# A change to a kernel

A Trainium2 kernel in raw Bass for eight cores. Each change is traced through the code before it is run; then its result is given, and at the end why.

## The inputs

From the reference program:

~~~python
kernel_name = 'mk_recurrent_d2_jaxref_1024_9b3c95'
~~~

The reference program's inputs, by name, type and shape, before any split over the cores:

~~~text
L0_attn_x: float32 [8, 4096, 1024]
L0_attn_Wk: float32 [1024, 1024]
L0_attn_Wv: float32 [1024, 1024]
L0_attn_Wr: float32 [1024, 1024]
L0_attn_Wo: float32 [1024, 1024]
L0_attn_time_decay: float32 [1024]
L0_attn_time_first: float32 [1024]
L0_ffn_w_gate: int32 [3072, 1024]
L0_ffn_w_up: int32 [3072, 1024]
L0_ffn_w_down: int32 [1024, 3072]
L1_attn_guidance_trajectories: float32 [512, 1024]
L1_ffn_weight: float32 [1024, 1024]
~~~

## The kernel

This version passes the check below. Parts that the changes do not touch are left out, as marked.

~~~python
import contextlib
import numpy as np
import ml_dtypes
import concourse.bass as bass
import concourse.mybir as mybir
from concourse.bass_utils import run_bass_kernel_spmd
F32 = mybir.dt.float32
BF16 = mybir.dt.bfloat16
I32 = mybir.dt.int32
AF = mybir.ActivationFunctionType
ALU = mybir.AluOpType
AX = mybir.AxisListType.X
S, D, HID, G = 4096, 1024, 3072, 512
T = 512
NT = T // 128
NCH = S // T
DB = D // 128
HB = HID // 128
GB = G // 128
NU = 28
NR = 4
XO = 8
KVR_BANKS = (6, 7, 0, 1, 2, 3)
def _r(t, pat, **kw):
    return t.rearrange(pat, **kw)
def window_weights():
    W = 8
    def pw(s, k):
        if s - W + k < 0 or s < 1:
            return 0.0
        w = min(s, W)
        j = k - (W - w)
        return 0.1 + 0.9 * j / (w - 1) if w > 1 else 0.1
# ... lines 34 to 44 left out
def build_fused():
    nc = bass.Bass("TRN2", target_bir_lowering=False)
    def dram(name, shape, dt, kind="ExternalInput"):
        return nc.dram_tensor(name, shape, dt, kind=kind).ap()
# ... lines 49 to 54 left out
    tf_c = dram("tf_c", [128, DB], F32)
    guid_d = dram("guid", [G, D], F32)
    wlT_d = dram("wlT", [D, D], F32)
    ident_d = dram("ident", [128, 128], BF16)
    mcat_d = dram("mcat", [128, 256], F32)
    mfirst_d = dram("mfirst", [128, 128], F32)
    ones_d = dram("ones", [128, 128], F32)
    out_d = dram("out", [S, D], F32, "ExternalOutput")
    b_kvr = dram("b_kvr", [8, 128, 3072], BF16, "Internal")
    b_gu = dram("b_gu", [12, 128, 4096], BF16, "Internal")
    b_o = dram("b_o", [2, 128, 4096], BF16, "Internal")
    b_d = dram("b_d", [6, 128, 4096], BF16, "Internal")
    es = contextlib.ExitStack()
    sbt = lambda name, shape, dt: es.enter_context(nc.sbuf_tensor(name, shape, dt))
    ring = [sbt("ring%d" % i, [128, 4096], BF16) for i in range(NR)]
    xbuf = [sbt("xa", [128, NT, D], F32), sbt("xb", [128, NT, D], F32)]
    xn0T = sbt("xn0T", [128, DB, T], BF16)
    kc = [sbt("kc%d" % i, [128, T], BF16) for i in range(2)]
    kvs = sbt("kvs", [128, 8, T], BF16)
    trs = sbt("trs", [128, DB, T], BF16)
    zs = [sbt("zs%d" % i, [128, T], F32) for i in range(2)]
    wkv = [sbt("wkv%d" % i, [128, T], BF16) for i in range(2)]
    h_sb = sbt("h", [128, HB, T], BF16)
    sgt = [sbt("sgt%d" % i, [128, T], BF16) for i in range(2)]
    g0 = [sbt("g0_%d" % i, [128, T], BF16) for i in range(2)]
    t1 = [sbt("t1_%d" % i, [128, T], BF16) for i in range(2)]
    xnt = [sbt("xnt%d" % i, [128, D], BF16) for i in range(2)]
    xn1T = sbt("xn1T", [128, DB, XO + T], BF16)
    eT = sbt("eT", [128, DB, T], BF16)
    dif = sbt("dif", [128, 5, D], BF16)
# ... lines 85 to 104 left out
    mv1 = sbt("mv1", [128, NT, 2], F32)
    rstd0 = sbt("rstd0", [128, NT], F32)
    rstd1 = sbt("rstd1", [128, NT], F32)
# ... lines 108 to 118 left out
    rsum = sbt("rsum", [128, 3], F32)
    gn2 = sbt("gn2", [128, GB], F32)
    ginv = sbt("ginv", [128, GB], F32)
    aw = sbt("aw", [128, DB], F32)
    awsum = sbt("awsum", [128, 1], F32)
    scaleB = sbt("scaleB", [128, 1], F32)
    rscB = sbt("rscB", [128, 1], F32)
    stmp = sbt("stmp", [128, 1], F32)
    ps = es.enter_context(nc.psum_tensor("ps", [128, 8, 512], F32))
    pt = [es_bank for es_bank in (ps[:, 4, :].bitcast(BF16), ps[:, 5, :].bitcast(BF16))]
    names = ["ident", "consts", "wl_in0", "wl_in1", "gu_in", "xin00", "xin01", "xin02", "xin03", "xin10", "xin11", "xin12", "xin13",
             "cl0", "cl1", "cl2", "cl3", "ld0", "ld1", "ld2", "ld3", "wb0", "wb1", "wb2", "wb3", "st0", "st1",
             "x0_tp", "x1_tp", "e_tp", "k_mm", "v_mm", "r_mm", "gate_mm", "up_mm", "o_mm", "du_mm", "dn_mm",
             "den_mm", "dots_mm", "gw_mm", "num_mm", "f1_mm", "g_tp", "tot_mm",
             "apre", "k_ev", "th_ev", "x0_ev", "x1_ev", "m2_a", "w_a", "sg_a", "exp_a", "g1_a", "s_ev", "g0_a",
             "gsq_a", "abs_a", "gt_ev",
             "dpre", "bs0_d", "bn0_d", "ap0_d", "t1_d", "x1_d", "bs1_d", "bn1_d", "ap1_d", "col_d", "kv_d",
             "e_d", "dif_ev", "den_d", "mc_d", "rs_d", "mg_d", "gw_ev", "tg_d", "h_d", "scan_d", "wkv_d", "out_d",
             "gnrm_d", "asum_d", "scl_d", "wp_d", "wl_d",
             "ld_o", "ld_d3", "ld_d5", "ppre", "pstep", "r0_p", "r1_p", "mag_p", "st_p", "x2_p", "ginv_p", "x2_d"]
    q = {n: es.enter_context(nc.semaphore(n)) for n in names}
    xin = [[q["xin%d%d" % (b, j)] for j in range(NT)] for b in range(2)]
    cl = [q["cl%d" % i] for i in range(NR)]
    ld = [q["ld%d" % i] for i in range(NR)]
    wb = [q["wb%d" % i] for i in range(NR)]
    st = [q["st0"], q["st1"]]
    def unit_bf(u):
        if u < 8:
            return b_kvr[u], 3072
        if u < 20:
            return b_gu[u - 8], 4096
        if u in (20, 24):
            return b_o[(u - 20) // 4], 4096
        return b_d[u - 21 if u < 24 else u - 22], 4096
    def unit_in(u):
        if u < 8:
            return w_kvr[u]
        if u < 20:
            return w_gu[u - 8]
        if u in (20, 24):
            return w_o[(u - 20) // 4]
        return w_d[u - 21 if u < 24 else u - 22]
    BF_FROM = (2, 3, 4, 5)
    def wait_landed(e, c, u):
        s = u % NR
        if c < BF_FROM[s]:
            e.wait_ge(cl[s], 16 * (7 * c + u // NR + 1))
        else:
            e.wait_ge(ld[s], 16 * (7 * (c - BF_FROM[s]) + u // NR + 1))
    def wait_written_back(e, c, u):
        s = u % NR
        if c == BF_FROM[s] - 1 and u >= NR:
            e.wait_ge(wb[s], 16 * (u // NR))
        elif c == BF_FROM[s] and u < NR:
            e.wait_ge(wb[s], 16 * 7)
    def wait_consumed(e, n):
        c, u = n // NU, n % NU
        if u < 8:
            e.wait_ge(q["r_mm"], 8 * c + u + 1)
        elif u < 20:
            e.wait_ge(q["up_mm"], 24 * c + 2 * (u - 8) + 2)
        elif u == 20 or u == 24:
            e.wait_ge(q["o_mm"], 8 * c + u - 16)
        elif u == 23 or u == 27:
            e.wait_ge(q["dn_mm"], 8 * c + u - 19)
        else:
            e.wait_ge(q["du_mm"], 4 * c + (u - 20 if u < 24 else u - 22))
    LC = NCH - 1
    DOT_BANKS = (0, 1, 2, 3)
    NUM_BANKS = (4, 0, 4, 6)
    last_g1 = [_r(trs[:, 2 * i:2 * i + 2, :], "p a t -> p (a t)") for i in range(NT)]
    last_gwT = [gwT[:], h_sb[:, 0, :].rearrange("p (g t) -> p g t", g=GB)]
    onesb = _r(gwT[:], "p g t -> p (g t)").bitcast(F32)[:, 0:128]
    xn0_flat = _r(xn0T[:], "p b t -> p (b t)").bitcast(F32)
    last_tg = [tg[0][:], tg[1][:], xn0_flat[:, 0:D], xn0_flat[:, D:2 * D]]
    def xtile(c, j):
        return xbuf[c % 2][:, j, :]
    idle_x = _r(xbuf[(LC + 1) % 2][:], "p j d -> p (j d)").bitcast(BF16)
    last_home = {20: ring[0][:], 21: ring[1][:], 22: ring[2][:], 23: ring[3][:],
                 24: idle_x[:, 0:4096], 25: idle_x[:, 4096:8192], 26: ring[0][:], 27: _r(xn0T[:], "p b t -> p (b t)")}
    last_sem = {24: q["ld_o"], 25: q["ld_d3"], 27: q["ld_d5"]}
    def wait_last_landed(e, u):
        if u in last_sem:
            e.wait_ge(last_sem[u], 16)
        else:
            e.wait_ge(ld[0 if u == 26 else u % NR], 16 * (7 * (LC - BF_FROM[u % NR if u < 24 else 0]) + (7 if u == 26 else 6)))
# ... lines 205 to 210 left out
    def sp(e):
        def load_x(c, j):
            r0 = c * T + j * 128
            e.dma_start(out=xtile(c, j), in_=x_in[r0:r0 + 128, :]).then_inc(xin[c % 2][j], 16)
        def store(t):
            e.wait_ge(q["x2_p"], t + 1)
            e.dma_start(out=out_d[t * 128:(t + 1) * 128, :], in_=tg[t % 2][:]).then_inc(st[t % 2], 16)
        def write_back(c, u):
            if 0 <= c and c == BF_FROM[u % NR] - 1:
                dst, cols = unit_bf(u)
                wait_landed(e, c, u)
                e.dma_start(out=dst, in_=ring[u % NR][:, 0:cols]).then_inc(wb[u % NR], 16)
# ... lines 223 to 239 left out
        def load_last(u):
            src, _ = unit_bf(u)
            sem = last_sem[u] if u in last_sem else ld[0 if u == 26 else u % NR]
            e.dma_start(out=last_home[u], in_=src).then_inc(sem, 16)
# ... lines 244 to 269 left out
        load_last(27)
        e.wait_ge(q["o_mm"], 8 * LC + 4)
        load_last(26)
        for i in range(NT):
            t = 4 * (NCH - 1) + i
            e.wait_ge(q["x2_d"], i + 1)
            e.dma_start(out=out_d[t * 128:(t + 1) * 128, :], in_=last_tg[i]).then_inc(st[t % 2], 16)
        for b in range(2):
            e.wait_ge(st[b], 16 * 16)
    def pool(e):
        steps = [0]
        def fence(ins):
            ins.then_inc(q["pstep"], 1)
            steps[0] += 1
            e.wait_ge(q["pstep"], steps[0])
        def rsqrt(dst, v, n, done):
            y, a = py_[:, 0:n], pa_[:, 0:n]
            fence(e.tensor_tensor(y, v, mhalf[:, 0:n], ALU.pow))
            fence(e.tensor_tensor(a, y, y, ALU.mult))
            fence(e.tensor_tensor(a, a, v, ALU.mult))
            fence(e.tensor_scalar(a, a, -0.5, 1.5, ALU.mult, ALU.add))
            ins = e.tensor_tensor(dst, y, a, ALU.mult)
            if done is None:
                fence(ins)
            else:
                ins.then_inc(q[done], 1)
        def cast(c, u):
            s = u % NR
            if c >= min(NCH, BF_FROM[s]):
                return
            _, cols = unit_bf(u)
            wait_consumed(e, c * NU + u - NR)
            wait_written_back(e, c, u)
            e.dma_start(out=ring[s][:, 0:cols], in_=unit_in(u)).then_inc(cl[s], 16)
        def first_cast(u):
            e.dma_start(out=ring[u][:, 0:3072], in_=unit_in(u)).then_inc(cl[u], 16)
        def ln0_rstd(c, p):
            e.wait_ge(q["bn0_d"], 4 * c + 2 * p + 2)
            fence(e.tensor_scalar(pv_[:, 0:2], mv0[:, 2 * p:2 * p + 2, 1], 1e-5, None, ALU.add))
            rsqrt(rstd0[:, 2 * p:2 * p + 2], pv_[:, 0:2], 2, "r0_p")
        def ln1_rstd(c, p):
            e.wait_ge(q["bn1_d"], 4 * c + 2 * p + 2)
            fence(e.tensor_scalar(pv_[:, 0:2], mv1[:, 2 * p:2 * p + 2, 1], 1e-5, None, ALU.add))
            rsqrt(rstd1[:, 2 * p:2 * p + 2], pv_[:, 0:2], 2, "r1_p")
        def last_rstd(j):
            e.wait_ge(q["bn1_d"], 4 * LC + j + 1)
            fence(e.tensor_scalar(pv_[:, 0:1], mv1[:, j:j + 1, 1], 1e-5, None, ALU.add))
            rsqrt(rstd1[:, j:j + 1], pv_[:, 0:1], 1, "r1_p")
# ... lines 318 to 334 left out
        def window_stats(c):
            if c > 0:
                e.wait_ge(q["den_mm"], c)
                e.wait_ge(q["mg_d"], 4 * c)
                e.tensor_copy(w5[:, 0:1], w5[:, NT:NT + 1])
            e.wait_ge(q["m2_a"], 4 * (c + 1))
# ... lines 341 to 350 left out
        def last_add(c, i):
            t = 4 * c + i
            e.wait_ge(q["tg_d"], t + 1)
            e.tensor_tensor(tg[t % 2][:], tg[t % 2][:], xtile(c, i), ALU.add).then_inc(q["x2_p"], 1)
        def guidance_norms():
            e.wait_ge(q["gsq_a"], 4)
            fence(e.tensor_scalar(pv_[:], gn2[:], 1e-16, None, ALU.max))
            rsqrt(ginv[:], pv_[:], GB, "ginv_p")
# ... lines 359 to 388 left out
    def pe(e):
        def flip(bank, src, done):
            for b in range(DB):
                m = e.transpose(pt[bank][:, b * 128:(b + 1) * 128], src(b), identb[:])
            m.then_inc(q[done], 1)
        def x0_flip(c, j):
            e.wait_ge(q["ap0_d"], 4 * c + j + 1)
            if j >= 2:
                e.wait_ge(q["x0_ev"], 4 * c + j - 1)
            elif c == 1:
                e.wait_ge(q["scl_d"], 3)
                e.wait_ge(q["gt_ev"], 4)
            elif c > 1:
                e.wait_ge(q["gw_ev"], 4 * (c - 2) + j + 3)
            flip(j % 2, lambda b: xnt[j % 2][:, b * 128:(b + 1) * 128], "x0_tp")
        def x1_flip(c, j):
            e.wait_ge(q["ap1_d"], 4 * c + j + 1)
            if j >= 2:
                e.wait_ge(q["x1_ev"], 4 * c + j - 1)
            else:
                e.wait_ge(q["x0_ev"], 4 * (c + 1) + j + 3)
            flip(j % 2, lambda b: xnt[j % 2][:, b * 128:(b + 1) * 128], "x1_tp")
        def e_flip(c, j):
            e.wait_ge(q["e_d"], 4 * c + j + 1)
            if j >= 2:
                e.wait_ge(q["dif_ev"], 4 * c + j - 1)
            else:
                e.wait_ge(q["x1_ev"], 4 * c + j + 3)
            flip(j % 2, lambda b: eT[:, b, j * 128:(j + 1) * 128], "e_tp")
        def last_x1_flip(j):
            e.wait_ge(q["ap1_d"], 4 * LC + j + 1)
            if j > 0:
                e.wait_ge(q["x1_ev"], 4 * LC + j)
            else:
                e.wait_ge(q["gw_ev"], 4 * LC - 1)
            flip(0, lambda b: xnt[j % 2][:, b * 128:(b + 1) * 128], "x1_tp")
        def last_e_flip(j):
            e.wait_ge(q["e_d"], 4 * LC + j + 1)
            if j > 0:
                e.wait_ge(q["dif_ev"], 4 * LC + j)
            else:
                e.wait_ge(q["gw_ev"], 4 * LC)
            flip(1, lambda b: eT[:, b, j * 128:(j + 1) * 128], "e_tp")
        def last_den(p):
            e.wait_ge(q["w_a"], LC + 1 + p)
            if p == 0:
                e.wait_ge(q["g0_a"], 8 * LC + 6)
            else:
                e.wait_ge(q["gw_ev"], 4 * LC + 1)
            o = ps[:, 1 - p, 0:2]
            e.matmul(o, mcat[:, 0:128], w5[:, 1 + 2 * p:3 + 2 * p], start=True, stop=False)
            e.matmul(o, mcat[:, 128:256], w5[:, 2 * p:2 * p + 2], start=False, stop=True).then_inc(q["den_mm"], 1)
        def den(c):
            e.wait_ge(q["w_a"], c + 1)
            e.wait_ge(q["dif_ev"], 4 * c + 4)
            o = ps[:, 5, 0:NT]
            if c == 0:
                e.matmul(o[:, 0:1], mfirst[:], w5[:, 1:2], start=True, stop=True)
                e.matmul(o[:, 1:NT], mcat[:, 0:128], w5[:, 2:NT + 1], start=True, stop=False)
                m = e.matmul(o[:, 1:NT], mcat[:, 128:256], w5[:, 1:NT], start=False, stop=True)
            else:
                e.matmul(o, mcat[:, 0:128], w5[:, 1:NT + 1], start=True, stop=False)
                m = e.matmul(o, mcat[:, 128:256], w5[:, 0:NT], start=False, stop=True)
            m.then_inc(q["den_mm"], 1)
        def dots(c, i, bank):
            if c == LC and i == 0:
                e.wait_ge(q["e_d"], 4 * c + 1)
                e.wait_ge(q["g0_a"], 8 * c + 5)
            elif c == LC and i == 1:
                e.wait_ge(q["e_d"], 4 * c + 2)
                e.wait_ge(q["den_d"], 2 * c + 1)
            elif c == LC:
                e.wait_ge(q["e_d"], 4 * c + i + 1)
                e.wait_ge(q["g0_a"], 8 * c + 5 + i)
            elif i == 0:
                e.wait_ge(q["dif_ev"], 4 * c + 4)
            elif i == 1:
                e.wait_ge(q["den_d"], 2 * c + 1)
            else:
                e.wait_ge(q["gw_ev"], 4 * c + i - 1)
            for b in range(DB):
                m = e.matmul(ps[:, bank, :], eT[:, b, i * 128:(i + 1) * 128], guid_nT[:, b, :],
                             start=(b == 0), stop=(b == DB - 1))
            m.then_inc(q["dots_mm"], 1)
        def f1(c, i, bank):
            t = 4 * c + i
            if c == LC:
                if i > 0:
# ... lines 477 to 479 left out
            elif i > 0:
                e.wait_ge(q["tg_d"], t)
            else:
                e.wait_ge(q["k_ev"], 8 * (c + 1) + 7)
                e.wait_ge(q["kv_d"], 8 * (c + 1) + 7)
            if c == 0 and i == 0:
                e.wait_ge(q["wl_d"], 8)
            e.wait_ge(q["x1_ev"], t + 1)
            for b in range(DB):
                for h2 in range(2):
# ... lines 490 to 492 left out
        def gws(c, i, bank):
            t = 4 * c + i
            e.wait_ge(q["mg_d"], t + 1)
            for gi in range(GB):
                o = ps[:, bank, gi * 128:(gi + 1) * 128]
                m = e.matmul(o, exps[t % 3][:, gi * 128:(gi + 1) * 128], mg[t % 3][:, 0:128],
                             start=True, stop=(t == 0))
                if t > 0:
                    m = e.matmul(o, exps[(t - 1) % 3][:, gi * 128:(gi + 1) * 128],
                                 mg[(t - 1) % 3][:, 128:256], start=False, stop=True)
            m.then_inc(q["gw_mm"], 1)
        def num(c, i, bank):
# ... lines 505 to 507 left out
            elif i == 0:
                e.wait_ge(q["dif_ev"], 4 * c + 4)
                e.wait_ge(q["x1_ev"], 4 * c + 4)
            elif i == 1:
                e.wait_ge(q["den_d"], 2 * c + 3)
                e.wait_ge(q["gw_ev"], 4 * c + 2)
            elif i == 2:
                e.wait_ge(q["tg_d"], 4 * c + 1)
            else:
                e.wait_ge(q["g1_a"], 4 * c + 4)
            w = last_gwT[i % 2] if c == LC else gwT[:]
            e.wait_ge(q["mc_d"], t + 1)
            for h2 in range(2):
                e.matmul(ps[:, bank + h2, :], mc[t % 3][:, 0:128], dif[:, t % 5, h2 * 512:(h2 + 1) * 512],
                         start=True, stop=False)
            if t > 0:
                for h2 in range(2):
                    e.matmul(ps[0:32, bank + h2, :], mc[(t - 1) % 3][:, 128:160],
                             dif[:, (t - 1) % 5, h2 * 512:(h2 + 1) * 512], start=False, stop=False)
            e.wait_ge(q["gw_ev"], t + 1)
            for gi in range(GB):
                for h2 in range(2):
                    m = e.matmul(ps[:, bank + h2, :], w[:, gi, :], guidb[:, gi, h2 * 512:(h2 + 1) * 512],
                                 start=False, stop=(gi == GB - 1))
            m.then_inc(q["num_mm"], 1)
        def kvr(c):
            e.wait_ge(q["x0_ev"], 4 * c + 4)
            for eb in range(DB):
# ... lines 536 to 541 left out
                    elif c > 0 and n < 2:
                        e.wait_ge(q["s_ev"], 8 * c - 1 + n)
                    elif c > 0:
                        e.wait_ge(q["g0_a"], 8 * (c - 1) + 4 + n - 1)
                    for i in range(DB):
                        m = e.matmul(ps[:, KVR_BANKS[n % 6], :], wv[:, k, i, :], xn0T[:, i, :],
                                     start=(i == 0), stop=(i == DB - 1))
                    m.then_inc(q[done], 1)
                if c > 0:
                    if 1 <= eb < 3:
                        x1_flip(c - 1, 2 * eb - 2)
                        x1_flip(c - 1, 2 * eb - 1)
                    elif 3 <= eb < 5:
                        e_flip(c - 1, 2 * eb - 6)
                        e_flip(c - 1, 2 * eb - 5)
        def ug(c):
            for hb in range(HB):
                u = 8 + hb // 2
                if hb % 2 == 0:
                    wait_landed(e, c, u)
                wv = ring[u % NR][:].rearrange("p (b k i e) -> p b k i e", b=2, k=2, i=DB)
                for k, done, evicted in ((0, "gate_mm", "sg_a"), (1, "up_mm", "h_d")):
                    if hb >= 2:
                        e.wait_ge(q[evicted], 24 * c + hb - 1)
                    elif hb == 0 and k == 0:
                        e.wait_ge(q["th_ev"], 8 * c + 7)
                    elif hb == 0:
                        e.wait_ge(q["k_ev"], 8 * c + 8)
                    elif k == 0:
                        e.wait_ge(q["kv_d"], 8 * c + 8)
                    else:
                        e.wait_ge(q["th_ev"], 8 * c + 8)
                    for i in range(DB):
                        m = e.matmul(ps[:, (2 * hb + k) % 4, :], wv[:, hb % 2, k, i, :], xn0T[:, i, :],
                                     start=(i == 0), stop=(i == DB - 1))
                    m.then_inc(q[done], 1)
                if c > 0:
                    i, at = hb // 6, hb % 6
                    if hb == 0:
                        den(c - 1)
                    if at == 0:
                        dots(c - 1, i, 4 + i % 2)
                    elif at == 1:
                        f1(c - 1, i, 6)
                    elif at == 3:
                        gws(c - 1, i, 4 + i % 2)
                    elif at == 4:
                        num(c - 1, i, 6)
                else:
                    if 7 <= hb < 11:
                        gi = hb - 7
                        e.wait_ge(q["gnrm_d"], gi + 1)
                        if gi >= 2:
                            e.wait_ge(q["gt_ev"], gi - 1)
                        else:
                            e.wait_ge(q["x0_ev"], gi + 3)
                        flip(gi % 2, lambda b: xnt[gi % 2][:, b * 128:(b + 1) * 128], "g_tp")
                    elif hb == 22:
                        e.wait_ge(q["gt_ev"], 4)
                        e.wait_ge(q["consts"], 80)
                        e.wait_ge(q["asum_d"], 1)
                        e.matmul(ps[:, 4, 0:1], onesb, awsum[:], start=True, stop=True).then_inc(q["tot_mm"], 1)
        def od(c):
            for h2 in range(2):
                u = 20 + 4 * h2
                wait_landed(e, c, u)
                if h2 == 0:
                    e.wait_ge(q["out_d"], 8 * c + 8)
                wv = ring[u % NR][:].rearrange("p (i e) -> p i e", i=DB)
                for j in range(NT):
# ... lines 612 to 614 left out
                    elif c > 0:
                        e.wait_ge(q["tg_d"], 4 * c)
                    else:
                        e.wait_ge(q["kv_d"], 7)
                        e.wait_ge(q["k_ev"], 7)
                    for i in range(DB):
                        m = e.matmul(ps[:, 6 + j % 2, :], trs[:, i, j * 128:(j + 1) * 128], wv[:, i, :],
                                     start=(i == 0), stop=(i == DB - 1))
                    m.then_inc(q["o_mm"], 1)
                if h2 == 0:
                    e.wait_ge(q["h_d"], 24 * c + 24)
                elif c + 1 < NCH:
                    x0_flip(c + 1, 3)
                for v in range(3):
# ... lines 629 to 631 left out
                    for j in range(NT):
# ... lines 633 to 637 left out
                        if v == 2:
                            m.then_inc(q["dn_mm"], 1)
                        elif j == NT - 1:
                            m.then_inc(q["du_mm"], 1)
                    if h2 == 0 and c + 1 < NCH:
                        x0_flip(c + 1, v)
        def last_od():
            c = LC
            for h2 in range(2):
# ... lines 647 to 650 left out
                for j in range(NT):
                    if h2 == 1 or j >= 2:
                        e.wait_ge(q["s_ev"], 8 * c + 4 * h2 + j - 1)
                    else:
                        e.wait_ge(q["tg_d"], 4 * c)
                    for i in range(DB):
                        m = e.matmul(ps[:, 6 + j % 2, :], trs[:, i, j * 128:(j + 1) * 128], wv[:, i, :],
                                     start=(i == 0), stop=(i == DB - 1))
                    m.then_inc(q["o_mm"], 1)
            e.wait_ge(q["h_d"], 24 * c + 24)
            def down(j, h2, v):
                u = 21 + 4 * h2 + v
                if j == 0:
                    wait_last_landed(e, u)
                elif j >= 2 and v == 0:
                    e.wait_ge(q["g0_a"], 8 * c + 2 * (j - 2) + h2 + 1)
                wv = last_home[u].rearrange("p (b e) -> p b e", b=8)
                for b in range(8):
                    m = e.matmul(ps[:, 2 * (j % 2) + h2, :], h_sb[:, 8 * v + b, j * 128:(j + 1) * 128], wv[:, b, :],
                                 start=(v == 0 and b == 0), stop=(v == 2 and b == 7))
                if v == 2:
                    m.then_inc(q["dn_mm"], 1)
            for j in range(2):
                for h2 in range(2):
# ... lines 675 to 722 left out
    def dve(e):
        def ln0_stats(c, j):
            e.wait_ge(xin[c % 2][j], 16 * (c // 2 + 1))
            e.bn_stats(bst0[:, j, 0:6], xtile(c, j)[:, 0:512])
            e.bn_stats(bst0[:, j, 6:12], xtile(c, j)[:, 512:1024]).then_inc(q["bs0_d"], 1)
            e.wait_ge(q["bs0_d"], 4 * c + j + 1)
            e.bn_aggr(mv0[:, j, :], bst0[:, j, :]).then_inc(q["bn0_d"], 1)
        def ln0_apply(c, j):
            if j >= 2:
                e.wait_ge(q["x0_tp"], 4 * c + j - 1)
            elif c == 1:
                e.wait_ge(q["g_tp"], 4)
            elif c > 1:
                e.wait_ge(q["x1_tp"], 4 * (c - 2) + j + 3)
            e.wait_ge(q["r0_p"], 2 * c + j // 2 + 1)
            e.tensor_scalar(xnt[j % 2][:], xtile(c, j), mv0[:, j, 0:1], rstd0[:, j:j + 1],
                            ALU.subtract, ALU.mult).then_inc(q["ap0_d"], 1)
        def residual(c, h2, j):
            n = 8 * c + 4 * h2 + j
            half = slice(h2 * 512, (h2 + 1) * 512)
            e.wait_ge(q["g0_a"], n + 1)
            e.wait_ge(q["s_ev"], n + 1)
            e.tensor_tensor(t1[j % 2][:], kvs[:, 4 * h2 + j, :], g0[j % 2][:], ALU.mult).then_inc(q["t1_d"], 1)
            e.wait_ge(q["t1_d"], n + 1)
            e.tensor_tensor(xtile(c, j)[:, half], xtile(c, j)[:, half], t1[j % 2][:], ALU.add
                            ).then_inc(q["x1_d"], 1)
            e.wait_ge(q["x1_d"], n + 1)
            e.bn_stats(bst1[:, j, 6 * h2:6 * h2 + 6], xtile(c, j)[:, half]).then_inc(q["bs1_d"], 1)
            if h2 == 1:
                e.wait_ge(q["bs1_d"], n + 1)
                e.bn_aggr(mv1[:, j, :], bst1[:, j, :]).then_inc(q["bn1_d"], 1)
        def last_residual(j, h2):
            c = LC
            n = 8 * c + 2 * j + h2
            half = slice(h2 * 512, (h2 + 1) * 512)
            e.wait_ge(q["g0_a"], n + 1)
            e.wait_ge(q["s_ev"], 8 * c + 4 * h2 + j + 1)
            e.tensor_tensor(t1[h2][:], kvs[:, 4 * h2 + j, :], g0[h2][:], ALU.mult).then_inc(q["t1_d"], 1)
            e.wait_ge(q["t1_d"], n + 1)
            e.tensor_tensor(xtile(c, j)[:, half], xtile(c, j)[:, half], t1[h2][:], ALU.add).then_inc(q["x1_d"], 1)
            e.wait_ge(q["x1_d"], n + 1)
            e.bn_stats(bst1[:, j, 6 * h2:6 * h2 + 6], xtile(c, j)[:, half]).then_inc(q["bs1_d"], 1)
            if h2 == 1:
                e.wait_ge(q["bs1_d"], n + 1)
                e.bn_aggr(mv1[:, j, :], bst1[:, j, :]).then_inc(q["bn1_d"], 1)
        def ln1_apply(c, j):
            if j >= 2:
                e.wait_ge(q["x1_tp"], 4 * c + j - 1)
            elif c < LC:
                e.wait_ge(q["x0_tp"], 4 * (c + 1) + j + 3)
            if c < LC:
                e.wait_ge(q["r1_p"], 2 * c + j // 2 + 1)
            else:
                e.wait_ge(q["r1_p"], 2 * c + j + 1)
            e.tensor_scalar(xnt[j % 2][:], xtile(c, j), mv1[:, j, 0:1], rstd1[:, j:j + 1],
                            ALU.subtract, ALU.mult).then_inc(q["ap1_d"], 1)
        def diffs(c, j):
            e.wait_ge(q["x1_ev"], 4 * c + j + 1)
            a = XO + j * 128
            e.tensor_tensor(eT[:, :, j * 128:(j + 1) * 128], xn1T[:, :, a:a + 128], xn1T[:, :, a - 1:a + 127],
                            ALU.subtract).then_inc(q["e_d"], 1)
        def dif_evict(c, j):
            t = 4 * c + j
            e.wait_ge(q["e_tp"], t + 1)
            e.tensor_copy(dif[:, t % 5, :], pt[j % 2] if c < LC else pt[1]).then_inc(q["dif_ev"], 1)
        def kv(c, eb):
            e.wait_ge(q["k_ev"], 8 * c + eb + 1)
            e.wait_ge(q["v_mm"], 8 * c + eb + 1)
            e.tensor_tensor(kvs[:, eb, :], ps[:, KVR_BANKS[(3 * eb + 1) % 6], :], kc[eb % 2][:], ALU.mult
                            ).then_inc(q["kv_d"], 1)
        def recur(c, eb):
            n = 8 * c + eb
            z = zs[eb % 2]
            e.wait_ge(q["kv_d"], n + 1)
            e.tensor_tensor_scan(z[:], dec[:, eb:eb + 1].broadcast_to([128, T]), kvs[:, eb, :],
                                 zcarry[:, eb:eb + 1], ALU.mult, ALU.add).then_inc(q["scan_d"], 1)
            e.wait_ge(q["scan_d"], n + 1)
            e.scalar_tensor_tensor(wkv[eb % 2][:, 0:1], kvs[:, eb, 0:1], eu[:, eb:eb + 1], zcarry[:, eb:eb + 1],
                                   ALU.mult, ALU.add)
            e.scalar_tensor_tensor(wkv[eb % 2][:, 1:T], kvs[:, eb, 1:T], eu[:, eb:eb + 1], z[:, 0:T - 1],
                                   ALU.mult, ALU.add).then_inc(q["wkv_d"], 1)
            e.wait_ge(q["wkv_d"], n + 1)
            e.tensor_copy(zcarry[:, eb:eb + 1], z[:, T - 1:T])
            e.wait_ge(q["th_ev"], n + 1)
            e.scalar_tensor_tensor(trs[:, eb, :], trs[:, eb, :], 1.0, wkv[eb % 2][:], ALU.add, ALU.mult
                                   ).then_inc(q["out_d"], 1)
        def window_matrix(c, i):
            t = 4 * c + i
            e.wait_ge(q["st_p"], c + 1 if c < LC else c + 1 + i // 2)
            if t >= 3:
                e.wait_ge(q["num_mm"], t - 1)
            if t == 0:
                e.tensor_scalar(mc[0][:, 128:160], mcat[:, 128:160], c1s[:, 0:1], None, ALU.mult)
                e.tensor_scalar(mc[0][:, 0:128], mfirst[:], c1s[:, 0:1], None, ALU.mult).then_inc(q["mc_d"], 1)
            else:
                e.tensor_scalar(mc[t % 3][:], mcat[:, 0:160], c1s[:, i:i + 1], None, ALU.mult).then_inc(q["mc_d"], 1)
        def softmax_matrix(c, i):
            t = 4 * c + i
            e.wait_ge(q["exp_a"], t + 1)
            e.reciprocal(rsum[:, t % 3:t % 3 + 1], sume[:, t % 3:t % 3 + 1]).then_inc(q["rs_d"], 1)
            e.wait_ge(q["rs_d"], t + 1)
            if t >= 3:
                e.wait_ge(q["gw_mm"], t - 1)
            r, c2 = rsum[:, t % 3:t % 3 + 1], c2s[:, i:i + 1]
            if t == 0:
                e.tensor_scalar(mg[0][:, 128:256], mcat[:, 128:256], r, c2, ALU.mult, ALU.mult)
                e.tensor_scalar(mg[0][:, 0:128], mfirst[:], r, c2, ALU.mult, ALU.mult).then_inc(q["mg_d"], 1)
            else:
                e.tensor_scalar(mg[t % 3][:], mcat[:], r, c2, ALU.mult, ALU.mult).then_inc(q["mg_d"], 1)
        def gw_evict(c, i, bank):
            t = 4 * c + i
            e.wait_ge(q["gw_mm"], t + 1)
            if c == LC and i > 0:
                e.wait_ge(q["num_mm"], t - 1)
            elif t > 0:
                e.wait_ge(q["num_mm"], t)
            w = last_gwT[i % 2] if c == LC else gwT[:]
            if c == LC and i == 1:
                e.wait_ge(q["dn_mm"], 8 * NCH)
            e.tensor_copy(w, ps[:, bank, :].rearrange("p (g t) -> p g t", g=GB)).then_inc(q["gw_ev"], 1)
        def last_window_sum(p):
            e.wait_ge(q["den_mm"], LC + 1 + p)
            o = rden[:, 2 * p:2 * p + 2]
            e.tensor_scalar_max(o, ps[:, 1 - p, 0:2], 1e-8).then_inc(q["den_d"], 1)
            e.wait_ge(q["den_d"], 2 * LC + 2 * p + 1)
            e.reciprocal(o, o).then_inc(q["den_d"], 1)
        def window_sum(c):
            e.wait_ge(q["den_mm"], c + 1)
            e.tensor_scalar_max(rden[:], ps[:, 5, 0:NT], 1e-8).then_inc(q["den_d"], 1)
            e.wait_ge(q["den_d"], 2 * c + 1)
            e.reciprocal(rden[:], rden[:]).then_inc(q["den_d"], 1)
        def trajectory(c, i):
            t = 4 * c + i
            e.wait_ge(q["num_mm"], t + 1)
            e.wait_ge(q["g1_a"], t + 1)
            e.wait_ge(q["den_d"], 2 * c + 2)
            if t >= 2:
                e.wait_ge(st[t % 2], 16 * (t // 2))
            e.scalar_tensor_tensor(tg[t % 2][:], _r(ps[:, 6:8, :], "p a b -> p (a b)"), rden[:, i:i + 1], g1[:],
                                   ALU.mult, ALU.mult).then_inc(q["tg_d"], 1)
        def last_trajectory(c, i):
            t = 4 * c + i
            e.wait_ge(q["num_mm"], t + 1)
            e.wait_ge(q["g1_a"], t + 1)
            e.wait_ge(q["den_d"], 2 * c + 2 + 2 * (i // 2))
            if i < 2:
                e.wait_ge(st[t % 2], 16 * (t // 2))
            o = ps[:, NUM_BANKS[i]:NUM_BANKS[i] + 2, :]
            e.scalar_tensor_tensor(last_tg[i], _r(o, "p a b -> p (a b)"), rden[:, i:i + 1], last_g1[i],
                                   ALU.mult, ALU.mult).then_inc(q["tg_d"], 1)
            e.wait_ge(q["tg_d"], t + 1)
            e.tensor_tensor(last_tg[i], last_tg[i], xtile(c, i), ALU.add).then_inc(q["x2_d"], 1)
        def kvr(c):
            if c > 0:
                L = c - 1
                if L > 0:
                    e.tensor_copy(xn1T[:, :, XO - 1:XO], xn1T[:, :, XO + T - 1:XO + T]).then_inc(q["col_d"], 1)
                for j in range(3):
                    residual(L, 1, j)
                ln1_apply(L, 0)
                residual(L, 1, 3)
                ln1_apply(L, 1)
            if c == 0:
                for eb in range(DB):
                    kv(c, eb)
                return
            kv(c, 0)
            ln1_apply(L, 2)
            ln1_apply(L, 3)
            kv(c, 1)
            diffs(L, 0)
            diffs(L, 1)
            kv(c, 2)
            diffs(L, 2)
            diffs(L, 3)
            kv(c, 3)
            dif_evict(L, 0)
            dif_evict(L, 1)
            kv(c, 4)
            dif_evict(L, 2)
            dif_evict(L, 3)
            for eb in range(5, DB):
                kv(c, eb)
        def ug(c):
            L = c - 1
            for hb in range(HB):
                n = 24 * c + hb
                e.wait_ge(q["sg_a"], n + 1)
                e.wait_ge(q["up_mm"], n + 1)
                e.tensor_tensor(h_sb[:, hb, :], ps[:, (2 * hb + 1) % 4, :], sgt[hb % 2][:], ALU.mult
                                ).then_inc(q["h_d"], 1)
                if hb % 2 == 0 and hb < 16:
                    recur(c, hb // 2)
                if c > 0:
                    i, at = hb // 6, hb % 6
                    if hb == 0:
                        window_sum(L)
                    if at == 0:
                        window_matrix(L, i)
                    elif at == 1:
                        softmax_matrix(L, i)
                    elif at == 3:
                        gw_evict(L, i, 4 + i % 2)
                    elif at == 4:
                        trajectory(L, i)
                else:
                    prep(hb)
        def prep(hb):
            if 5 <= hb < 9:
# ... lines 932 to 938 left out
                else:
                    e.wait_ge(q["x0_tp"], gi + 3)
                e.tensor_scalar(xnt[gi % 2][:], guid_st[gi], ginv[:, gi:gi + 1], None, ALU.mult
                                ).then_inc(q["gnrm_d"], 1)
# ... lines 943 to 953 left out
        def ternary(i):
            e.tensor_scalar(wl_tern[:, i, :], wl_st[i], rscB[:, 0:1], 0.5, ALU.mult, ALU.is_gt)
            e.tensor_scalar(h_flag[i % 2], wl_st[i], rscB[:, 0:1], -0.5, ALU.mult, ALU.is_lt).then_inc(q["wp_d"], 1)
            e.wait_ge(q["wp_d"], i + 1)
            e.tensor_tensor(wl_tern[:, i, :], wl_tern[:, i, :], h_flag[i % 2], ALU.subtract).then_inc(q["wl_d"], 1)
        h_flag = [zs[i][:].bitcast(BF16) for i in range(2)]
        def od(c):
# ... lines 961 to 1042 left out
        last_od()
    def act(e):
        def x0_evict(c, j):
            e.wait_ge(q["x0_tp"], 4 * c + j + 1)
            e.copy(xn0T[:, :, j * 128:(j + 1) * 128], _r(pt[j % 2], "p (i t) -> p i t", i=DB)
                   ).then_inc(q["x0_ev"], 1)
        def x1_evict(c, j):
            e.wait_ge(q["x1_tp"], 4 * c + j + 1)
            if j == 3 and c > 0:
                e.wait_ge(q["col_d"], c)
            a = XO + j * 128
            e.copy(xn1T[:, :, a:a + 128], _r(pt[j % 2] if c < LC else pt[0], "p (i t) -> p i t", i=DB)).then_inc(q["x1_ev"], 1)
        def square(c, j):
            t = 4 * c + j
            e.wait_ge(q["dif_ev"], t + 1)
            if j == 0 and c > 0:
                e.wait_ge(q["st_p"], c)
                e.wait_ge(q["tg_d"], 4 * c)
            if t > 0:
                e.wait_ge(q["m2_a"], t)
            e.activation(g1[:], dif[:, t % 5, :], AF.Square, accum_out=m2[:, j:j + 1]).then_inc(q["m2_a"], 1)
        def weights(c):
            e.wait_ge(q["mag_p"], c + 1)
            e.activation(w5[:, 1:NT + 1], mag[:], AF.Tanh, scale=2.0).then_inc(q["w_a"], 1)
        def last_weights(p):
            e.wait_ge(q["mag_p"], LC + 1 + p)
            e.activation(w5[:, 1 + 2 * p:3 + 2 * p], mag[:, 2 * p:2 * p + 2], AF.Tanh, scale=2.0).then_inc(q["w_a"], 1)
        def softmax_exp(c, i, bank):
            t = 4 * c + i
            e.wait_ge(q["dots_mm"], t + 1)
            e.wait_ge(q["st_p"], c + 1 if c < LC else c + 1 + i // 2)
            if t >= 3:
                e.wait_ge(q["gw_mm"], t - 1)
                e.wait_ge(q["rs_d"], t - 2)
            e.activation(exps[t % 3][:], ps[:, bank, :], AF.Exp, scale=esc[:, i:i + 1],
                         accum_out=sume[:, t % 3:t % 3 + 1]).then_inc(q["exp_a"], 1)
        def gate1(c, i, bank):
            t = 4 * c + i
            e.wait_ge(q["f1_mm"], t + 1)
            if i > 0:
                e.wait_ge(q["tg_d"], t)
            else:
                e.wait_ge(q["m2_a"], 4 * c + 4)
            e.activation(g1[:], _r(ps[:, bank:bank + 2, :], "p a b -> p (a b)"), AF.Silu, scale=scaleB[:, 0:1]
                         ).then_inc(q["g1_a"], 1)
        def last_gate1(c, i, bank):
            t = 4 * c + i
            e.wait_ge(q["f1_mm"], t + 1)
            e.activation(last_g1[i], _r(ps[:, bank:bank + 2, :], "p a b -> p (a b)"), AF.Silu, scale=scaleB[:, 0:1]
                         ).then_inc(q["g1_a"], 1)
        def down_gate(c, h2, j):
            n = 8 * c + 4 * h2 + j
            e.wait_ge(q["dn_mm"], n + 1)
            if n >= 2:
                e.wait_ge(q["t1_d"], n - 1)
            e.activation(g0[j % 2][:], ps[:, j, :], AF.Silu, scale=1.0 / 16129.0).then_inc(q["g0_a"], 1)
        def last_down_gate(j, h2):
            n = 8 * LC + 2 * j + h2
            e.wait_ge(q["dn_mm"], n + 1)
            e.wait_ge(q["t1_d"], n - 1)
            e.activation(g0[h2][:], ps[:, 2 * (j % 2) + h2, :], AF.Silu, scale=1.0 / 16129.0).then_inc(q["g0_a"], 1)
        def attn_evict(c, h2, j):
            n = 8 * c + 4 * h2 + j
            e.wait_ge(q["o_mm"], n + 1)
            e.activation(kvs[:, 4 * h2 + j, :], ps[:, 6 + j % 2, :], AF.Copy, scale=0.5).then_inc(q["s_ev"], 1)
        def kvr(c):
            L = c - 1
            for eb in range(DB):
                n = 8 * c + eb
                e.wait_ge(q["k_mm"], n + 1)
                if n >= 2:
                    e.wait_ge(q["kv_d"], n - 1)
                e.copy(kc[eb % 2][:], ps[:, KVR_BANKS[3 * eb % 6], :]).then_inc(q["k_ev"], 1)
                e.wait_ge(q["r_mm"], n + 1)
                if eb == 0 and c > 0:
                    e.wait_ge(q["o_mm"], 8 * c)
                e.activation(trs[:, eb, :], ps[:, KVR_BANKS[(3 * eb + 2) % 6], :], AF.Tanh, scale=0.5
                             ).then_inc(q["th_ev"], 1)
                if c > 0:
                    if 1 <= eb < 3:
                        x1_evict(L, 2 * eb - 2)
                        x1_evict(L, 2 * eb - 1)
                    elif 4 <= eb < 6:
                        square(L, 2 * eb - 8)
                        square(L, 2 * eb - 7)
                    elif eb == 7:
                        weights(L)
        def ug(c):
            L = c - 1
            for hb in range(HB):
                n = 24 * c + hb
                if c > 0:
                    if hb % 6 == 1:
                        softmax_exp(L, hb // 6, 4 + hb // 6 % 2)
                    elif hb % 6 == 2:
                        gate1(L, hb // 6, 6)
                else:
                    prep(hb)
                e.wait_ge(q["gate_mm"], n + 1)
                if n >= 2:
                    e.wait_ge(q["h_d"], n - 1)
                e.activation(sgt[hb % 2][:], ps[:, 2 * hb % 4, :], AF.Silu, scale=1.0 / 127.0
                             ).then_inc(q["sg_a"], 1)
# ... lines 1146 to 1238 left out
    def blocks(w, dt):
        w = np.asarray(w, dt)
        o, i = w.shape
        return w.reshape(o // 128, 128, i // 128, 128).transpose(0, 3, 2, 1)
    def halves(w, dt):
        w = np.asarray(w, dt)
        o, i = w.shape
        return w.reshape(2, o // 2, i // 128, 128).transpose(0, 3, 2, 1)
# ... lines 1247 to 1263 left out
_NC_CACHE = {}
def kernel(**inputs):
    x = np.asarray(inputs["L0_attn_x"], np.float32)
    B = x.shape[0]
# ... lines 1268 to 1279 left out
~~~

## The check

Each version is built for the chip and then run in the instruction-level simulator with its race detector on. The run must end, and the outputs must be finite and agree with the reference within bounds. A version can fail by a data race, a semaphore race, a deadlock, NaN or inf, wrong values, a read of memory that it has not written, or a refusal by the build. The simulator fills memory that was never written with NaN and refuses most reads of bytes that still belong to an earlier tile.

## Change 1, to the kernel above

~~~diff
--- before.py
+++ after.py
@@ -64,6 +64,7 @@
     b_gu = dram("b_gu", [12, 128, 4096], BF16, "Internal")
     b_o = dram("b_o", [2, 128, 4096], BF16, "Internal")
     b_d = dram("b_d", [6, 128, 4096], BF16, "Internal")
+    row_d = dram("row", [1, D], BF16, "Internal")
     es = contextlib.ExitStack()
     sbt = lambda name, shape, dt: es.enter_context(nc.sbuf_tensor(name, shape, dt))
     ring = [sbt("ring%d" % i, [128, 4096], BF16) for i in range(NR)]
@@ -128,12 +129,12 @@
     pt = [es_bank for es_bank in (ps[:, 4, :].bitcast(BF16), ps[:, 5, :].bitcast(BF16))]
     names = ["ident", "consts", "wl_in0", "wl_in1", "gu_in", "xin00", "xin01", "xin02", "xin03", "xin10", "xin11", "xin12", "xin13",
              "cl0", "cl1", "cl2", "cl3", "ld0", "ld1", "ld2", "ld3", "wb0", "wb1", "wb2", "wb3", "st0", "st1",
-             "x0_tp", "x1_tp", "e_tp", "k_mm", "v_mm", "r_mm", "gate_mm", "up_mm", "o_mm", "du_mm", "dn_mm",
+             "x0_tp", "x1_tp", "e_tp", "sh0", "sh1", "cr0", "cr1", "row", "k_mm", "v_mm", "r_mm", "gate_mm", "up_mm", "o_mm", "du_mm", "dn_mm",
              "den_mm", "dots_mm", "gw_mm", "num_mm", "f1_mm", "g_tp", "tot_mm",
              "apre", "k_ev", "th_ev", "x0_ev", "x1_ev", "m2_a", "w_a", "sg_a", "exp_a", "g1_a", "s_ev", "g0_a",
              "gsq_a", "abs_a", "gt_ev",
              "dpre", "bs0_d", "bn0_d", "ap0_d", "t1_d", "x1_d", "bs1_d", "bn1_d", "ap1_d", "col_d", "kv_d",
-             "e_d", "dif_ev", "den_d", "mc_d", "rs_d", "mg_d", "gw_ev", "tg_d", "h_d", "scan_d", "wkv_d", "out_d",
+             "row0_d", "e_d", "dif_ev", "den_d", "mc_d", "rs_d", "mg_d", "gw_ev", "tg_d", "h_d", "scan_d", "wkv_d", "out_d",
              "gnrm_d", "asum_d", "scl_d", "wp_d", "wl_d",
              "ld_o", "ld_d3", "ld_d5", "ppre", "pstep", "r0_p", "r1_p", "mag_p", "st_p", "x2_p", "ginv_p", "x2_d"]
     q = {n: es.enter_context(nc.semaphore(n)) for n in names}
@@ -142,6 +143,8 @@
     ld = [q["ld%d" % i] for i in range(NR)]
     wb = [q["wb%d" % i] for i in range(NR)]
     st = [q["st0"], q["st1"]]
+    sh = [q["sh0"], q["sh1"]]
+    cr = [q["cr0"], q["cr1"]]
     def unit_bf(u):
         if u < 8:
             return b_kvr[u], 3072
@@ -186,6 +189,7 @@
     LC = NCH - 1
     DOT_BANKS = (0, 1, 2, 3)
     NUM_BANKS = (4, 0, 4, 6)
+    xnt1 = [_r(h_sb[:, 2 * j:2 * j + 2, :], "p a t -> p (a t)") for j in range(NT)]
     last_g1 = [_r(trs[:, 2 * i:2 * i + 2, :], "p a t -> p (a t)") for i in range(NT)]
     last_gwT = [gwT[:], h_sb[:, 0, :].rearrange("p (g t) -> p g t", g=GB)]
     onesb = _r(gwT[:], "p g t -> p (g t)").bitcast(F32)[:, 0:128]
@@ -407,14 +411,7 @@
                 e.wait_ge(q["x1_ev"], 4 * c + j - 1)
             else:
                 e.wait_ge(q["x0_ev"], 4 * (c + 1) + j + 3)
-            flip(j % 2, lambda b: xnt[j % 2][:, b * 128:(b + 1) * 128], "x1_tp")
-        def e_flip(c, j):
-            e.wait_ge(q["e_d"], 4 * c + j + 1)
-            if j >= 2:
-                e.wait_ge(q["dif_ev"], 4 * c + j - 1)
-            else:
-                e.wait_ge(q["x1_ev"], 4 * c + j + 3)
-            flip(j % 2, lambda b: eT[:, b, j * 128:(j + 1) * 128], "e_tp")
+            flip(j % 2, lambda b: xnt1[j][:, b * 128:(b + 1) * 128], "x1_tp")
         def last_x1_flip(j):
             e.wait_ge(q["ap1_d"], 4 * LC + j + 1)
             if j > 0:
@@ -440,7 +437,7 @@
             e.matmul(o, mcat[:, 128:256], w5[:, 2 * p:2 * p + 2], start=False, stop=True).then_inc(q["den_mm"], 1)
         def den(c):
             e.wait_ge(q["w_a"], c + 1)
-            e.wait_ge(q["dif_ev"], 4 * c + 4)
+            e.wait_ge(q["x1_ev"], 4 * c + 4)
             o = ps[:, 5, 0:NT]
             if c == 0:
                 e.matmul(o[:, 0:1], mfirst[:], w5[:, 1:2], start=True, stop=True)
@@ -461,7 +458,7 @@
                 e.wait_ge(q["e_d"], 4 * c + i + 1)
                 e.wait_ge(q["g0_a"], 8 * c + 5 + i)
             elif i == 0:
-                e.wait_ge(q["dif_ev"], 4 * c + 4)
+                e.wait_ge(q["e_d"], 4 * c + 4)
             elif i == 1:
                 e.wait_ge(q["den_d"], 2 * c + 1)
             else:
@@ -551,9 +548,6 @@
                     if 1 <= eb < 3:
                         x1_flip(c - 1, 2 * eb - 2)
                         x1_flip(c - 1, 2 * eb - 1)
-                    elif 3 <= eb < 5:
-                        e_flip(c - 1, 2 * eb - 6)
-                        e_flip(c - 1, 2 * eb - 5)
         def ug(c):
             for hb in range(HB):
                 u = 8 + hb // 2
@@ -733,7 +727,7 @@
             elif c == 1:
                 e.wait_ge(q["g_tp"], 4)
             elif c > 1:
-                e.wait_ge(q["x1_tp"], 4 * (c - 2) + j + 3)
+                e.wait_ge(q["x0_tp"], 4 * (c - 1) + j + 3)
             e.wait_ge(q["r0_p"], 2 * c + j // 2 + 1)
             e.tensor_scalar(xnt[j % 2][:], xtile(c, j), mv0[:, j, 0:1], rstd0[:, j:j + 1],
                             ALU.subtract, ALU.mult).then_inc(q["ap0_d"], 1)
@@ -766,15 +760,18 @@
                 e.wait_ge(q["bs1_d"], n + 1)
                 e.bn_aggr(mv1[:, j, :], bst1[:, j, :]).then_inc(q["bn1_d"], 1)
         def ln1_apply(c, j):
-            if j >= 2:
-                e.wait_ge(q["x1_tp"], 4 * c + j - 1)
-            elif c < LC:
-                e.wait_ge(q["x0_tp"], 4 * (c + 1) + j + 3)
             if c < LC:
+                o = xnt1[j]
+                e.wait_ge(q["dn_mm"], 8 * c + 5)
                 e.wait_ge(q["r1_p"], 2 * c + j // 2 + 1)
             else:
+                o = xnt[j % 2][:]
+                if j >= 2:
+                    e.wait_ge(q["x1_tp"], 4 * c + j - 1)
+                else:
+                    e.wait_ge(q["x0_tp"], 4 * c + j + 3)
                 e.wait_ge(q["r1_p"], 2 * c + j + 1)
-            e.tensor_scalar(xnt[j % 2][:], xtile(c, j), mv1[:, j, 0:1], rstd1[:, j:j + 1],
+            e.tensor_scalar(o, xtile(c, j), mv1[:, j, 0:1], rstd1[:, j:j + 1],
                             ALU.subtract, ALU.mult).then_inc(q["ap1_d"], 1)
         def diffs(c, j):
             e.wait_ge(q["x1_ev"], 4 * c + j + 1)
@@ -783,8 +780,18 @@
                             ALU.subtract).then_inc(q["e_d"], 1)
         def dif_evict(c, j):
             t = 4 * c + j
-            e.wait_ge(q["e_tp"], t + 1)
+            e.wait_ge(q["e_tp"], j + 1)
             e.tensor_copy(dif[:, t % 5, :], pt[j % 2] if c < LC else pt[1]).then_inc(q["dif_ev"], 1)
+        def token_diffs(c, j):
+            t = 4 * c + j
+            e.wait_ge(sh[j % 2], 32 * (2 * c + j // 2 + 1))
+            if j > 0:
+                e.wait_ge(cr[(j - 1) % 2], 16 * (2 * c + (j - 1) // 2 + 1))
+            elif c > 0:
+                e.wait_ge(q["row"], 16 * c)
+            else:
+                e.wait_ge(q["row0_d"], 1)
+            e.tensor_tensor(dif[:, t % 5, :], xnt1[j], dif[:, t % 5, :], ALU.subtract).then_inc(q["dif_ev"], 1)
         def kv(c, eb):
             e.wait_ge(q["k_ev"], 8 * c + eb + 1)
             e.wait_ge(q["v_mm"], 8 * c + eb + 1)
@@ -877,6 +884,8 @@
                 L = c - 1
                 if L > 0:
                     e.tensor_copy(xn1T[:, :, XO - 1:XO], xn1T[:, :, XO + T - 1:XO + T]).then_inc(q["col_d"], 1)
+                else:
+                    e.memset(dif[0:1, 0, :], 0.0).then_inc(q["row0_d"], 1)
                 for j in range(3):
                     residual(L, 1, j)
                 ln1_apply(L, 0)
@@ -890,17 +899,17 @@
             ln1_apply(L, 2)
             ln1_apply(L, 3)
             kv(c, 1)
+            kv(c, 2)
             diffs(L, 0)
             diffs(L, 1)
-            kv(c, 2)
+            kv(c, 3)
             diffs(L, 2)
             diffs(L, 3)
-            kv(c, 3)
-            dif_evict(L, 0)
-            dif_evict(L, 1)
             kv(c, 4)
-            dif_evict(L, 2)
-            dif_evict(L, 3)
+            token_diffs(L, 0)
+            token_diffs(L, 1)
+            token_diffs(L, 2)
+            token_diffs(L, 3)
             for eb in range(5, DB):
                 kv(c, eb)
         def ug(c):
@@ -909,6 +918,8 @@
                 n = 24 * c + hb
                 e.wait_ge(q["sg_a"], n + 1)
                 e.wait_ge(q["up_mm"], n + 1)
+                if hb == 0 and 0 < c < LC:
+                    e.wait_ge(cr[1], 16 * 2 * c)
                 e.tensor_tensor(h_sb[:, hb, :], ps[:, (2 * hb + 1) % 4, :], sgt[hb % 2][:], ALU.mult
                                 ).then_inc(q["h_d"], 1)
                 if hb % 2 == 0 and hb < 16:
@@ -1052,6 +1063,24 @@
                 e.wait_ge(q["col_d"], c)
             a = XO + j * 128
             e.copy(xn1T[:, :, a:a + 128], _r(pt[j % 2] if c < LC else pt[0], "p (i t) -> p i t", i=DB)).then_inc(q["x1_ev"], 1)
+        def shift(c, j):
+            t = 4 * c + j
+            if t >= 5:
+                e.wait_ge(q["num_mm"], t - 3)
+            if j == 0 and c > 0:
+                e.wait_ge(cr[1], 16 * 2 * c)
+                e.dma_start(out=dif[0:1, t % 5, :], in_=row_d).then_inc(q["row"], 16)
+            e.wait_ge(q["ap1_d"], t + 1)
+            e.dma_start(out=dif[1:113, t % 5, :], in_=xnt1[j][0:112, :]).then_inc(sh[j % 2], 16)
+            e.dma_start(out=dif[113:128, t % 5, :], in_=xnt1[j][112:127, :]).then_inc(sh[j % 2], 16)
+            if j < 3:
+                if t >= 4:
+                    e.wait_ge(q["num_mm"], t - 2)
+                e.dma_start(out=dif[0:1, (t + 1) % 5, :], in_=xnt1[j][127:128, :]).then_inc(cr[j % 2], 16)
+            elif c + 1 < LC:
+                if c > 0:
+                    e.wait_ge(q["row"], 16 * c)
+                e.dma_start(out=row_d, in_=xnt1[j][127:128, :]).then_inc(cr[j % 2], 16)
         def square(c, j):
             t = 4 * c + j
             e.wait_ge(q["dif_ev"], t + 1)
@@ -1119,12 +1148,15 @@
                 e.activation(trs[:, eb, :], ps[:, KVR_BANKS[(3 * eb + 2) % 6], :], AF.Tanh, scale=0.5
                              ).then_inc(q["th_ev"], 1)
                 if c > 0:
+                    if eb < 2:
+                        shift(L, 2 * eb)
+                        shift(L, 2 * eb + 1)
                     if 1 <= eb < 3:
                         x1_evict(L, 2 * eb - 2)
                         x1_evict(L, 2 * eb - 1)
-                    elif 4 <= eb < 6:
-                        square(L, 2 * eb - 8)
-                        square(L, 2 * eb - 7)
+                    elif 5 <= eb < 7:
+                        square(L, 2 * eb - 10)
+                        square(L, 2 * eb - 9)
                     elif eb == 7:
                         weights(L)
         def ug(c):
~~~

### Trace

1. Hunks in order.
 - `row_d`: a DRAM row of 1 x 1024 BF16.
 - New semaphores `sh0/sh1`, `cr0/cr1`, `row`, `row0_d`, and the lists `sh`, `cr`.
 - `xnt1[j]` views `h_sb` blocks 2j and 2j+1 as [128, 1024] BF16.
 - `x1_flip` reads `xnt1[j]`; `e_flip` is removed, with its waits on `e_d`, `dif_ev`, `x1_ev`.
 - `den` waits `x1_ev`; `dots` i=0 waits `e_d`; PE `kvr` drops the e flips.
 - `ln0_apply` waits `x0_tp`; `ln1_apply` writes `xnt1[j]` after `dn_mm`.
 - `dif_evict` counts `e_tp` from 0; `token_diffs` subtracts in place in `dif`.
 - DVE `kvr` gains a memset of `dif[0:1, 0, :]` and a new order; DVE `ug` waits `cr[1]`.
 - Act gains `shift` (three or four DMAs); the squares move one step later.

2. Does `xnt1` overwrite `h_sb` while the down matmuls still read it? Blocks 0..7 are read by v=0. The wait is `dn_mm >= 8 * c + 5`. In `od`, v is the outer loop and j the inner, and `dn_mm` counts v=2. The fifth increment of a chunk is h2=1, v=2, j=0, issued after all v=0 matmuls of h2=1. The Trainium skill's TensorE page says that matmuls complete in program order, so blocks 0..7 are free.

3. Does the next `h_sb` write overtake readers of `xnt1`? The readers are the x1 flips, the shift DMAs, the carry DMAs and `token_diffs`. `diffs` waits `x1_ev`, which follows the flips. `token_diffs` waits on `sh` for all j and on `cr` for j-1. The j=3 row write is covered by `cr[1] >= 16 * 2 * c`: with c=1, L=0, j=1 and j=3 give 32. For c=7, L=6 writes no row and no wait is needed. The totals are right, provided that each intermediate threshold identifies its own DMA; that is taken up in step 7.

4. Are the `dif` slots free? Slot t%5 held tile t-5, read by num(t-5) and num(t-4). `num_mm >= t - 3` means that nums 0..t-4 are done. At t=5 this is 2, so num(0) and num(1). The carry into slot (t+1)%5 waits `num_mm >= t - 2`, the same rule shifted by one. Row 0 is written by the memset (c=0, `row0_d`), by `row_d` (c=1..6) or by the carry; rows 1..112 and 113..127 by the two shift DMAs. All 128 rows are written. The in-place subtract uses identical patterns for output and second input.

5. Are the PSUM hand-offs still ordered? Banks 4 and 5 hold only x1 flips in this phase for c < LC. `den` uses bank 5 after `x1_ev >= 4 * c + 4`. `dots` i=0 uses bank 4 after `e_d >= 4 * c + 4`, and each `diffs` waits its `x1_ev`, so the evictions are over. `e_tp` now counts only `last_e_flip`, matching `j + 1`. For `ln0_apply`, c=2, j=0, `x0_tp >= 7` means that chunk 1's flip of j=2 is done, the last user of `xnt[0]`.

6. Can the new order deadlock? DVE applies LN1 for j=0,1 before `kv(c, 0)`, so Act's `shift(L, 0)` and `shift(L, 1)` at eb=0 proceed. LN1 for j=2,3 follows `kv(c, 0)`, which needs only k and v of eb=0, so the eb=1 shifts proceed. DVE's first `diffs` come after `kv(c, 2)`; its k eviction needs Act past eb=1, where `kv_d` of eb=0 suffices. No cycle appears in the printed lines. The left-out `od` parts of DVE and Act cannot be checked.

7. Does each `sh` and `cr` threshold name one set of increments? `shift` increments `sh[j % 2]` twice by 16.
 For c=0, j=0 adds 32 to `sh[0]` and j=2 adds another 32 to the same semaphore. `token_diffs(0, 0)` waits `sh[0] >= 32 * (0 + 0 + 1)` = 32; `token_diffs(0, 2)` waits 64.
 Is j=0's wait, or anything that implies its DMA has landed, ahead of j=2's issue? Act's queue at eb=0 is k evict, tanh, `shift(L, 0)`, `shift(L, 1)`. At eb=1 it is k evict, tanh, `shift(L, 2)`, `shift(L, 3)`, then x1 evicts.
 The waits in front of `shift(0, 2)` are `k_mm`, `kv_d`, `r_mm` and `ap1_d >= 3`. `ln1_apply(L, 2)` waits `dn_mm` and `r1_p`. `kv` waits `k_ev` and `v_mm`. None waits on `sh` or `cr`. The first DVE `sh` wait comes after `kv(c, 4)`, later than Act's eb=1 shifts.
 So all four DMAs on `sh[0]` can be in flight at once. Two from j=2, or a mix of partial counts, can bring 32 while j=0's rows are still landing.

8. Does one issuing queue save it? Both are Act DMAs. The Trainium skill's DMA page states that completion is not FIFO per issuing engine, and that two DMAs in flight on one semaphore let the earlier threshold pass early. It asks for one semaphore per in-flight slot. The shapes here differ too: a 112-partition copy uses 16 engines and a 15-partition copy 15, so the shares land on unequal sets.

9. The same question for `cr`. `cr[0]` takes j=0 and j=2; `token_diffs(c, 1)` waits 16 for c=0, and j=2's carry can supply it. `cr[1]` takes j=1 and the row write of j=3; `token_diffs(c, 2)` waits 16 for c=0, and j=3 can supply it. A middle chunk, c=3, has `sh[0]` threshold 32*7 = 224 against 192 from earlier chunks, and both j=0 and j=2 are outstanding again. For the last shifted chunk, c=6, `sh` is unchanged in this respect. Across chunks the order holds, since `token_diffs(c, 3)` waits the full `sh[1]` count and `token_diffs(c, 2)` the full `sh[0]` count. The fault lies within each chunk.

10. Values: the zero row, the shift by one token and the subtraction agree with the former transposed difference. No NaN source shows, since the waits cover every row by their intended totals.

11. Ranking: buffers, banks and dependency order close. The two-way split of `sh` and `cr` covers four in-flight tiles with two semaphores, and it is met already in the first shifted chunk. The forecast is a semaphore race at the `sh[0]` wait of `token_diffs`. A data race on `dif` is the consequence of the same cause. A pass remains possible only if the checker orders DMAs of one queue.

Verdict before the run: it fails with a semaphore race (chance of passing: 15 in 100).

### Result

The version failed with a semaphore race.

~~~text
SemaphoreRace: DVE (I-11797) waits for semaphore $130 sh0 >= 32, which can be met by Activation (I-14602) (incremented it to 16), Activation (I-14603) (incremented it to 32) and also by Activation (I-14615) (incremented it to 48), Activation (I-14616) (incremented it to 64): on hardware the wait may pass after either.
~~~

## Trying a fix

Step 7 found it: `sh0 >= 32` is the wait of `token_diffs(0, 0)`; I-14602 and I-14603 are tile 0's copies, I-14615 and I-14616 tile 2's. Each tile of a chunk needs its own `sh`, and its own `cr` for the same slip in step 9.

~~~diff
--- before.py
+++ after.py
@@ -130,5 +130,5 @@
     names = ["ident", "consts", "wl_in0", "wl_in1", "gu_in", "xin00", "xin01", "xin02", "xin03", "xin10", "xin11", "xin12", "xin13",
              "cl0", "cl1", "cl2", "cl3", "ld0", "ld1", "ld2", "ld3", "wb0", "wb1", "wb2", "wb3", "st0", "st1",
-             "x0_tp", "x1_tp", "e_tp", "sh0", "sh1", "cr0", "cr1", "row", "k_mm", "v_mm", "r_mm", "gate_mm", "up_mm", "o_mm", "du_mm", "dn_mm",
+             "x0_tp", "x1_tp", "e_tp", "sh0", "sh1", "sh2", "sh3", "cr0", "cr1", "cr2", "cr3", "row", "k_mm", "v_mm", "r_mm", "gate_mm", "up_mm", "o_mm", "du_mm", "dn_mm",
              "den_mm", "dots_mm", "gw_mm", "num_mm", "f1_mm", "g_tp", "tot_mm",
              "apre", "k_ev", "th_ev", "x0_ev", "x1_ev", "m2_a", "w_a", "sg_a", "exp_a", "g1_a", "s_ev", "g0_a",
@@ -144,6 +144,6 @@
     wb = [q["wb%d" % i] for i in range(NR)]
     st = [q["st0"], q["st1"]]
-    sh = [q["sh0"], q["sh1"]]
-    cr = [q["cr0"], q["cr1"]]
+    sh = [q["sh%d" % j] for j in range(NT)]
+    cr = [q["cr%d" % j] for j in range(NT)]
     def unit_bf(u):
         if u < 8:
@@ -785,7 +785,7 @@
         def token_diffs(c, j):
             t = 4 * c + j
-            e.wait_ge(sh[j % 2], 32 * (2 * c + j // 2 + 1))
+            e.wait_ge(sh[j], 32 * (c + 1))
             if j > 0:
-                e.wait_ge(cr[(j - 1) % 2], 16 * (2 * c + (j - 1) // 2 + 1))
+                e.wait_ge(cr[j - 1], 16 * (c + 1))
             elif c > 0:
                 e.wait_ge(q["row"], 16 * c)
@@ -920,5 +920,5 @@
                 e.wait_ge(q["up_mm"], n + 1)
                 if hb == 0 and 0 < c < LC:
-                    e.wait_ge(cr[1], 16 * 2 * c)
+                    e.wait_ge(cr[3], 16 * c)
                 e.tensor_tensor(h_sb[:, hb, :], ps[:, (2 * hb + 1) % 4, :], sgt[hb % 2][:], ALU.mult
                                 ).then_inc(q["h_d"], 1)
@@ -1069,17 +1069,17 @@
                 e.wait_ge(q["num_mm"], t - 3)
             if j == 0 and c > 0:
-                e.wait_ge(cr[1], 16 * 2 * c)
+                e.wait_ge(cr[3], 16 * c)
                 e.dma_start(out=dif[0:1, t % 5, :], in_=row_d).then_inc(q["row"], 16)
             e.wait_ge(q["ap1_d"], t + 1)
-            e.dma_start(out=dif[1:113, t % 5, :], in_=xnt1[j][0:112, :]).then_inc(sh[j % 2], 16)
-            e.dma_start(out=dif[113:128, t % 5, :], in_=xnt1[j][112:127, :]).then_inc(sh[j % 2], 16)
+            e.dma_start(out=dif[1:113, t % 5, :], in_=xnt1[j][0:112, :]).then_inc(sh[j], 16)
+            e.dma_start(out=dif[113:128, t % 5, :], in_=xnt1[j][112:127, :]).then_inc(sh[j], 16)
             if j < 3:
                 if t >= 4:
                     e.wait_ge(q["num_mm"], t - 2)
-                e.dma_start(out=dif[0:1, (t + 1) % 5, :], in_=xnt1[j][127:128, :]).then_inc(cr[j % 2], 16)
+                e.dma_start(out=dif[0:1, (t + 1) % 5, :], in_=xnt1[j][127:128, :]).then_inc(cr[j], 16)
             elif c + 1 < LC:
                 if c > 0:
                     e.wait_ge(q["row"], 16 * c)
-                e.dma_start(out=row_d, in_=xnt1[j][127:128, :]).then_inc(cr[j % 2], 16)
+                e.dma_start(out=row_d, in_=xnt1[j][127:128, :]).then_inc(cr[j], 16)
         def square(c, j):
             t = 4 * c + j
~~~

Each `sh[j]` gains 32 per shifted chunk and each `cr[j]` 16, but `cr[3]` gains nothing at c=6, where no row is written. The next chunk's increments follow `ap1_d`, which DVE raises only after the earlier `token_diffs` waits, so no later DMA can meet an earlier count. `cr[3]` counts row writes alone, hence `16 * c` in both places. The risk is four more semaphores, and a hidden fault in the `dif` or `h_sb` reuse; the printed waits on `num_mm`, `row` and `dn_mm` appear to cover it. Chance of passing: 86 in 100.

The patched version passed the check.

The run confirms, in the simulator (the patched version was not run on a chip), that the race on `sh0` is gone and no other fault shows. The patch cures the fault: each `sh[j]` and `cr[j]` wait counts everything issued on it so far. It keeps the whole change and adds no wait, so it gives up no overlap, only four more semaphores. The `cr` split was not run alone, so its need rests on the code. The printed lines show no further place to mend.

## Why change 1 failed

The rule is the Trainium skill's DMA page: completion is not FIFO per issuing engine, and two DMAs in flight on one semaphore let a threshold below their full sum pass early. A later increment is safe when ordered after the wait, or after the increments that the wait counts. Before the change `e_flip` and `dif_evict` protected this path: no DMA was in it, and PE completed its transposes in order.

A chip could be harmed: the same page reports stale data from this pattern in one test program on trn2, so DVE could subtract rows not yet landed (not run for this kernel).

The trace in hindsight. Steps 7 and 8 decided it, and step 9's counts (224 against 192 at c=3) recount correctly.

Step 1 says that `shift` has "three or four DMAs". For c=6, j=3 the test `c + 1 < LC` is 7 < 7, so there are two.

Step 9 named a second fault, `cr[0]` and `cr[1]` shared the same way. The message does not reach it, and the patched version lacks it because `cr[j]` is separate.

The passing run settles, for the simulator, step 6's doubt over the left-out `od` parts and step 10's values.

To carry over. When a change issues several DMAs before the first wait on them, list all that can be in flight on each semaphore. A threshold below their full sum, such as j and j+2 sharing `sh[j % 2]`, does not tell which one landed, even when one queue issues them.
